# FFN expert phase: second gathered item transposed on the tensor engine, plane splitting moved to GpSimd, and scalar, vector and sync work reordered

A Trainium2 kernel in raw Bass, reviewed for correctness before it was run.

## The reference

~~~python
import numpy as np
import jax
import jax.numpy as jnp
def _softmax(x, axis=-1):
    return jax.nn.softmax(x, axis=axis)
def _gelu(x):
    return jax.nn.gelu(x, approximate=True)
def _silu(x):
    return jax.nn.silu(x)
def _sigmoid(x):
    return jax.nn.sigmoid(x)
def _layernorm(x, axis=-1, eps=1e-05):
    m = jnp.mean(x, axis=axis, keepdims=True)
    v = jnp.var(x, axis=axis, keepdims=True)
    return (x - m) / jnp.sqrt(v + eps)
def _scatter_add(tgt, idx, src, axis=0):
    return tgt.at[idx].add(src)
def _segment_sum(src, seg, n):
    return jax.ops.segment_sum(src, seg, n)
kernel_name = 'mk_macaron_d1_jaxref_r4_24a286'
def setup_inputs(seed: int=0):
    np.random.seed(seed)
    _w = jnp.asarray
    def _L0_attn_setup():
        import jax, jax.numpy as jnp
        import numpy as np
        import math
        B, T, D, H = (4, 512, 256, 16)
        HD = D // H
        ROPE_BASE = 10000.0
        def apply_rope(x):
            t, hd = (x.shape[2], x.shape[3])
            half = hd // 2
            theta = 1.0 / ROPE_BASE ** (jnp.arange(0, hd, 2, dtype=jnp.float32) / hd)
            pos = jnp.arange(1, t + 1, dtype=jnp.float32)
            ang = pos[:, None] * theta[None, :]
            ang = jnp.concatenate([ang, ang], axis=-1)
            sin, cos = (jnp.sin(ang), jnp.cos(ang))
            rot = jnp.concatenate([-x[..., half:], x[..., :half]], axis=-1)
            return x * cos[None, None, :, :] + rot * sin[None, None, :, :]
        key = jax.random.key(seed)
        ks = jax.random.split(key, 9)
        s = 1.0 / math.sqrt(D)
        return {'x': jax.random.normal(ks[0], (B, T, D), dtype=jnp.float32), 'Wq': jax.random.normal(ks[1], (D, D), dtype=jnp.float32) * s, 'bq': jax.random.normal(ks[2], (D,), dtype=jnp.float32) * 0.01, 'Wk': jax.random.normal(ks[3], (D, D), dtype=jnp.float32) * s, 'bk': jax.random.normal(ks[4], (D,), dtype=jnp.float32) * 0.01, 'Wv': jax.random.normal(ks[5], (D, D), dtype=jnp.float32) * s, 'bv': jax.random.normal(ks[6], (D,), dtype=jnp.float32) * 0.01, 'Wo': jax.random.normal(ks[7], (D, D), dtype=jnp.float32) * s, 'bo': jax.random.normal(ks[8], (D,), dtype=jnp.float32) * 0.01}
    _L0_attn_in = _L0_attn_setup()
    def _L0_ffn_setup():
        import jax, jax.numpy as jnp
        import numpy as np
        B, S, D = (4, 1024, 256)
        E, F_EXP = (16, 512)
        F_C = 2.0
        F_SH = 512
        key = jax.random.key(seed)
        ks = jax.random.split(key, 8)
        s = 0.02
        return {'hidden_states': jax.random.normal(ks[0], (B, S, D), jnp.float32), 'gate_w': jax.random.normal(ks[1], (E, D), jnp.float32) * s, 'Wg': jax.random.normal(ks[2], (E, F_EXP, D), jnp.float32) * s, 'Wu': jax.random.normal(ks[3], (E, F_EXP, D), jnp.float32) * s, 'Wd': jax.random.normal(ks[4], (E, D, F_EXP), jnp.float32) * s, 'Ws_g': jax.random.normal(ks[5], (F_SH, D), jnp.float32) * s, 'Ws_u': jax.random.normal(ks[6], (F_SH, D), jnp.float32) * s, 'Ws_d': jax.random.normal(ks[7], (D, F_SH), jnp.float32) * s}
    _L0_ffn_in = _L0_ffn_setup()
    _d = {'L0_attn_x': _L0_attn_in['x'], 'L0_attn_Wq': _L0_attn_in['Wq'], 'L0_attn_bq': _L0_attn_in['bq'], 'L0_attn_Wk': _L0_attn_in['Wk'], 'L0_attn_bk': _L0_attn_in['bk'], 'L0_attn_Wv': _L0_attn_in['Wv'], 'L0_attn_bv': _L0_attn_in['bv'], 'L0_attn_Wo': _L0_attn_in['Wo'], 'L0_attn_bo': _L0_attn_in['bo'], 'L0_ffn_gate_w': _L0_ffn_in['gate_w'], 'L0_ffn_Wg': _L0_ffn_in['Wg'], 'L0_ffn_Wu': _L0_ffn_in['Wu'], 'L0_ffn_Wd': _L0_ffn_in['Wd'], 'L0_ffn_Ws_g': _L0_ffn_in['Ws_g'], 'L0_ffn_Ws_u': _L0_ffn_in['Ws_u'], 'L0_ffn_Ws_d': _L0_ffn_in['Ws_d']}
    _x0 = _d['L0_attn_x']
    _d['L0_attn_x'] = jax.random.normal(jax.random.fold_in(jax.random.key(seed), 1), (2, 2048, 256), dtype=_x0.dtype)
    del _x0
    return _d
def reference(L0_attn_x, L0_attn_Wq, L0_attn_bq, L0_attn_Wk, L0_attn_bk, L0_attn_Wv, L0_attn_bv, L0_attn_Wo, L0_attn_bo, L0_ffn_gate_w, L0_ffn_Wg, L0_ffn_Wu, L0_ffn_Wd, L0_ffn_Ws_g, L0_ffn_Ws_u, L0_ffn_Ws_d):
    def _L0_attn_ref(x, Wq, bq, Wk, bk, Wv, bv, Wo, bo):
        import jax, jax.numpy as jnp
        import numpy as np
        import math
        B, T, D, H = (4, 512, 256, 16)
        HD = D // H
        ROPE_BASE = 10000.0
        def apply_rope(x):
            t, hd = (x.shape[2], x.shape[3])
            half = hd // 2
            theta = 1.0 / ROPE_BASE ** (jnp.arange(0, hd, 2, dtype=jnp.float32) / hd)
            pos = jnp.arange(1, t + 1, dtype=jnp.float32)
            ang = pos[:, None] * theta[None, :]
            ang = jnp.concatenate([ang, ang], axis=-1)
            sin, cos = (jnp.sin(ang), jnp.cos(ang))
            rot = jnp.concatenate([-x[..., half:], x[..., :half]], axis=-1)
            return x * cos[None, None, :, :] + rot * sin[None, None, :, :]
        b, t, d = x.shape
        h, hd = (H, HD)
        q = x @ Wq.T + bq
        k = x @ Wk.T + bk
        v = x @ Wv.T + bv
        split = lambda z: z.reshape(b, t, h, hd).transpose(0, 2, 1, 3)
        q, k, v = (split(q), split(k), split(v))
        q = apply_rope(q)
        k = apply_rope(k)
        scale = math.sqrt(hd)
        att = jnp.einsum('bhqd,bhkd->bhqk', q, k) / scale
        mask = jnp.tril(jnp.ones((t, t), dtype=bool))
        att = jnp.where(mask[None, None, :, :], att, -jnp.inf)
        att = jax.nn.softmax(att, axis=-1)
        y = jnp.einsum('bhqk,bhkd->bhqd', att, v)
        y = y.transpose(0, 2, 1, 3).reshape(b, t, d)
        y = y @ Wo.T + bo
        return y
    def _L0_ffn_ref(hidden_states, gate_w, Wg, Wu, Wd, Ws_g, Ws_u, Ws_d):
        import jax, jax.numpy as jnp
        import numpy as np
        B, S, D = (4, 1024, 256)
        E, F_EXP = (16, 512)
        F_C = 2.0
        F_SH = 512
        b, s, d = hidden_states.shape
        e = gate_w.shape[0]
        cap = int(s * F_C / e)
        logits = jnp.einsum('bsd,ed->bse', hidden_states, gate_w)
        scores = jax.nn.softmax(logits, axis=-1).transpose(0, 2, 1)
        topk_w, topk_idx = jax.lax.top_k(scores, cap)
        x_tok = jnp.take_along_axis(hidden_states[:, None, :, :], topk_idx[..., None], axis=2)
        g = jnp.einsum('becd,efd->becf', x_tok, Wg)
        u = jnp.einsum('becd,efd->becf', x_tok, Wu)
        h = jax.nn.gelu(g, approximate=False) * u
        eo = jnp.einsum('becf,edf->becd', h, Wd) * topk_w[..., None]
        offs = (jnp.arange(b) * s)[:, None, None]
        flat_idx = (topk_idx + offs).reshape(-1)
        flat = jnp.zeros((b * s, d), hidden_states.dtype)
        flat = flat.at[flat_idx].add(eo.reshape(-1, d))
        out = flat.reshape(b, s, d)
        gs = jnp.einsum('bsd,fd->bsf', hidden_states, Ws_g)
        us = jnp.einsum('bsd,fd->bsf', hidden_states, Ws_u)
        shared = jnp.einsum('bsf,df->bsd', jax.nn.gelu(gs, approximate=False) * us, Ws_d)
        return out + shared
    x = L0_attn_x
    x = x + 0.5 * _L0_ffn_ref(_layernorm(x, axis=-1), L0_ffn_gate_w, L0_ffn_Wg, L0_ffn_Wu, L0_ffn_Wd, L0_ffn_Ws_g, L0_ffn_Ws_u, L0_ffn_Ws_d)
    x = x + _L0_attn_ref(_layernorm(x, axis=-1), L0_attn_Wq, L0_attn_bq, L0_attn_Wk, L0_attn_bk, L0_attn_Wv, L0_attn_bv, L0_attn_Wo, L0_attn_bo)
    x = x + 0.5 * _L0_ffn_ref(_layernorm(x, axis=-1), L0_ffn_gate_w, L0_ffn_Wg, L0_ffn_Wu, L0_ffn_Wd, L0_ffn_Ws_g, L0_ffn_Ws_u, L0_ffn_Ws_d)
    return x
_drawn_inputs = setup_inputs
def setup_inputs(seed=0):
    import zlib
    import numpy as np
    out = dict(_drawn_inputs(seed))
    spreads = {}
    factors = {'L0_attn_bq': 58.644,
     'L0_attn_bk': 64.0,
     'L0_attn_bv': 5.7,
     'L0_attn_bo': 16.242,
     'L0_ffn_gate_w': 8.0,
     'L0_ffn_Wg': 8.0,
     'L0_ffn_Wu': 8.0,
     'L0_ffn_Wd': 8.0,
     'L0_ffn_Ws_g': 4.386,
     'L0_ffn_Ws_u': 5.078,
     'L0_ffn_Ws_d': 4.747}
    for name, (base, spread) in spreads.items():
        noise = np.random.default_rng([zlib.crc32(name.encode()), seed]).standard_normal(out[name].shape)
        drawn = base * np.exp(spread * noise) if base else spread * noise
        out[name] = jnp.asarray(drawn.astype(out[name].dtype))
    for name, factor in factors.items():
        out[name] = (out[name] * factor).astype(out[name].dtype)
    return out
~~~

## The kernel before

This version passed the check below.

Parts that the change does not touch are left out, as marked.

~~~python
import itertools
from contextlib import ExitStack
import numpy as np
B, S, D = 2, 2048, 256
N = B * S
P = 128
NT = N // P
TPB = S // P
NQ = NT // 4
E, F = 16, 512
CAP = S * 2 // E
H, HD = 16, 16
VW = HD + 1
DC = D // P
FC = F // P
ROW = D + E
WQ = 16
EPS = 1e-5
SAFE_NORMS = 14000.0
XQ_AT = 100 * 1024
EARLY = 2
WARM = 16
EO_AT, TRIG_AT = 164 * 1024, 132 * 1024 + 32
LEAD_AT = 16 * 1024
QKV_AT = 216 * 1024
COLUMNS_AT = (32 * 1024, 64 * 1024)
TURNED_EARLY = 3
RAW_AT = 150 * 1024
AHEAD, READY, APART = 4, 7, 6
LOADS = 30
BIASED = 62
TURNED = 16
NBITS = 30
ROWS_RING = 4
# ... lines 35 to 106 left out
class Planner:
    EXP, EXP_ENDS, SCORED, VALUED, FREED = 0.905, 1.03, 0.21, 0.1, 0.08
    DRAIN, KEYS, SCORES, ROWS, VALUES, PIECE = 0.114, 0.12, 0.213, 0.026, 0.427, 0.78
    COPY, ADD, MASK, MASK_IN, MASK_OUT = 3.0, 1.5, 0.65, 0.1, 0.8
    WAITING, LATE, WIDTH, RUN = 0.6, 2.0, 100, 3
# ... lines 112 to 228 left out
class Program:
    def __init__(self, nc, ins, out):
# ... lines 231 to 236 left out
        def dram(name, shape):
            return nc.dram_tensor(name, shape, self.f32, kind="Internal").ap()
# ... lines 239 to 255 left out
    def scope(self):
# ... lines 257 to 259 left out
        st.sb = lambda name, shape, dt=self.f32: st.enter_context(nc.sbuf_tensor(tag + name, shape, dt))
        st.ps = lambda name, shape, dt=self.f32: st.enter_context(nc.psum_tensor(tag + name, shape, dt))
        st.sem = lambda name: st.enter_context(nc.semaphore(tag + name))
# ... lines 263 to 274 left out
    def load_constants(self, st):
# ... lines 276 to 281 left out
        G = P // WQ
# ... lines 283 to 351 left out
        g.tensor_copy(self.powers[:, :], self.bits[:, :])
        g.tensor_copy(self.same_expert[:, :], self.same_raw)
        for tt in range(TPB):
            m = g.tensor_scalar(self.token_of[:, tt, :], self.place.to_broadcast([P, E]), float(tt * P), None, self.ALU.add)
        m.then_inc(self.s_const, 1)
    def ffn(self, x, out, first=0, ready=0, lead=False):
        nc, ALU, ACT, AX, bass = self.nc, self.ALU, self.ACT, self.AX, self.bass
        f32, f32r, bf16 = self.f32, self.f32r, self.bf16
        J, NI, W = NQ, NQ + E, 4 * P
        KN = 6
        with self.scope() as t:
            KB = 1024
            region = lambda name, size: self.region(t, name, size)
            base = nc.sbuf_base + -nc.sbuf_base % 32
            assert base == self.stage_at
            weights_at = [region("weights0", 24 * KB)]
            raw = [t.sb("raw_g", [P, DC, F]), t.sb("raw_u", [P, DC, F])]
            assert nc.sbuf_base == base + COLUMNS_AT[0] and COLUMNS_AT[1] == COLUMNS_AT[0] + 32 * KB
            columns_at = [region(f"columns{h}", 32 * KB) for h in range(2)]
            raw.append(t.sb("raw_d", [P, FC, D]))
            assert nc.sbuf_base == base + XQ_AT
            hidden_at = region("hidden", 32 * KB)
            weights_at.append(region("weights1", 24 * KB))
            XT = [self.columns[h][:, :, :, :] for h in range(2)]
# ... lines 376 to 385 left out
            eo = self.eo
            xr = t.sb("xr", [P, 2, 4, ROW])
            wt = t.sb("wt", [P, 2, 4])
            scores = t.sb("scores", [P, 4, B, 4, E])
            routing_at = region("routing", 10 * KB)
            rows = routing_at("rows", [P, 4, P], f32)
            planes = routing_at("planes", [P, 4, 2 * D], self.u16)
            turned_planes = routing_at("turned_planes", [P, 4, 2, DC, P], self.u16, 4 * KB)
            idx = t.sb("idx", [P, E, B, CAP // P], self.i32)
            st6, mv = t.sb("st6", [P, 2, 4, 6]), t.sb("mv", [P, 2, 4, 2])
# ... lines 396 to 402 left out
            pX, pC = t.ps("pX", [P, W]), t.ps("pC", [P, W])
            spare = xr[:, :, :, :].rearrange("p k q w -> p k (q w)")
            mean = pC[:, 0:2 * 4 * 2].rearrange("p (k j w) -> p k j w", k=2, j=4) if lead else mv
            lg, dif, ex = (spare[:, k, o:o + NT * E].rearrange("p (t e) -> p t e", e=E)
# ... lines 407 to 469 left out
            TE = TPB * E
            G = P // WQ
            NG = E // G
            FAR, ROUND = 4096.0, float(3 << 22)
# ... lines 474 to 476 left out
            TG = 4
            NTG = TPB // TG
# ... lines 479 to 603 left out
            R = J - 2
# ... lines 605 to 617 left out
            def split_hi(a, k, w):
                s_wh.done(a.activation(weight(k, w, 0), raw[w][:, :, :], ACT.Copy))
            def split_lo(eng, k, w, by):
                by.done(eng.tensor_tensor(weight(k, w, 1), raw[w][:, :, :], weight(k, w, 0).bitcast(f32), ALU.subtract))
            def on_sync(sp):
                def load_x(q):
                    s_x[q].done(sp.dma_start(xq(q), xv[q]))
                def load_weight(e, w):
                    s_wl.wait(sp, 3 * (e - 1) + w + 1)
                    s_raw[w].done(sp.dma_start(raw[w][:, :, :], expert_src[w][e]))
                def load_residual(d):
                    s_so[d % 2].wait(sp, d // 2)
                    s_res[d % 2].done(sp.dma_start(eo[:, d % 2, :, :], xv[d]))
                def turn_planes(item):
                    s_planes.wait(sp, item - J)
                    s_joined.wait(sp, DC * (item - J - 1))
                    s_planes_turned.done(sp.dma_start_transpose(turned_planes[:, :, :, :, :].rearrange("p q h c t -> p (q h c) t"),
                                                                planes[:, :, :].rearrange("p q w -> p (q w)")))
                for q in range(J):
                    if q >= first and not ready:
                        load_x(q)
                    if lead and q == 4:
                        self.load_masks(sp)
                for w in range(3):
                    s_raw[w].done(sp.dma_start(raw[w][:, :, :], shared_src[w]))
# ... lines 643 to 657 left out
                load_residual(2)
                load_residual(3)
                load_residual(4)
                load_residual(5)
                load_weight(1, 0)
                load_residual(6)
                load_residual(7)
                load_weight(1, 1)
                load_weight(1, 2)
                turn_planes(J + 1)
                for e in range(2, E):
                    load_weight(e, 0)
                    load_weight(e, 1)
                    turn_planes(J + e)
                    load_weight(e, 2)
                if lead:
                    self.load_projection_weights(sp)
                    s_wl.wait(sp, 3 * E)
                    for k in range(2):
                        s_so[k].wait(sp, J // 2 + 1)
                    for q in range(2):
                        self.counter(f"proj_x_lead{q}", 16).done(sp.dma_start(self.lead_x[q][:, :, :], ov[q]))
                    s_D.wait(sp, 2 * (NI - 1))
                    for k in range(S // W):
# ... lines 682 to 687 left out
            def on_tensor(t_):
                def turn_x(q):
# ... lines 690 to 696 left out
                    if ready and left(q) <= 2:
                        t_.wait_ge(*self.lowered[left(q) - 1])
                    else:
                        s_xl.wait(t_, lowered(left(q)))
                    for j in range(4):
                        for c in range(DC):
                            m = t_.transpose(pT(q, c)[:, j * P:(j + 1) * P], row(q, j, slice(c * P, (c + 1) * P)), self.ident[:, :])
                    s_LT.done(m)
                def logits(q):
                    if ready and q < 2:
                        t_.wait_ge(*self.lowered[q])
                    else:
                        t_.wait_ge(*s_xl.at(lowered(q + 1)))
                    b, r = q // 4, q % 4
                    if ready and r == 0:
# ... lines 712 to 732 left out
                def gu(s, f, hook={}, h=None):
                    i = s - 1
                    n, k, col = number(s, f, h), slot(i), column(i)
                    if f == 0:
                        s_xl.wait(t_, lowered(max(i + 1, J)))
                        if i < J:
                            t_.wait_ge(*s_wls.at(2))
# ... lines 740 to 811 left out
                    s_ev.wait(t_, 2 * d)
                    t_.wait_ge(*s_hl.at(4 * d + 2 * FC - 1))
                    last_row(d, 2, range(FC - 1))
                    t_.wait_ge(*s_hl.at(4 * d + 2 * FC))
                    last_row(d, 2, range(FC - 1, FC))
                    last_row(d, 3, range(FC))
                def turn(item, c):
                    if c == 0:
                        s_rows[item % 2].wait(t_, (item - J) // 2 + 1)
                    for q in range(4):
                        m = t_.transpose(turned(c)[:, q * P:(q + 1) * P], xr[:, item % 2, q, c * P:(c + 1) * P], self.ident[:, :])
                    s_T.done(m)
                if lead:
                    t_.wait_ge(self.s_ident, 16)
                for q in range(J + 2):
                    if (TURNED_EARLY if ready else 0) <= q < J:
                        turn_x(q)
                    if q >= 2:
                        logits(q - 2)
# ... lines 831 to 850 left out
                down(J + 1, 0)
                turn(J, 0)
                turn(J, 1)
                down(J + 1, 1)
                for s in range(J + 1, NI + (2 if lead else 0)):
                    if s <= NI:
                        gu(s, 0)
                        if lead and s == NI:
                            down(s, 0)
                            down(s, 1)
                        gu(s, 1)
                    if s > NI:
                        last_down(NI - 1)
                    elif s > J + 1 and not (lead and s == NI):
                        down(s, 0)
                        down(s, 1)
                    if s <= NI:
                        gu(s, 2)
                        gu(s, 3)
                if not lead:
                    last_item(NI)
# ... lines 872 to 875 left out
            def on_scalar(a):
# ... lines 877 to 888 left out
                        s_LT.wait(a, q - KN + 1)
                    for j in range(4):
                        m = a.activation(xn(q)[:, j, :], xq(q)[:, j, :], ACT.Identity, bias=shift[:, n % 2, j:j + 1],
                                         scale=rstd[:, n % 2, j:j + 1])
                    s_xn.done(m)
                def columns(q):
                    a.wait_ge(*s_LT.at(q + 1))
                    for c in range(DC):
                        s_xh.done(a.activation(XT[0][:, q, c, :], pT(q, c), ACT.Copy))
                def part_planes(item):
                    s_rows[item % 2].wait(a, (item - J) // 2 + 1)
                    s_planes_turned.wait(a, item - J - 1)
                    halves = xr[:, item % 2, :, 0:D].bitcast(self.u16).rearrange("p q (d h) -> p q h d", h=2)
                    s_planes.done(a.activation(planes[:, :, :].rearrange("p q (h d) -> p q h d", h=2), halves, ACT.Copy))
                def join_planes(item):
                    n, col = item - J, column(item)
                    s_planes_turned.wait(a, n)
                    s_U.wait(a, 4 * (item - 1))
                    for c in range(DC):
                        s_joined.done(a.activation(joined[:, col, c, :].bitcast(self.u16).rearrange("p (q t h) -> p q t h", t=P, h=2),
                                                   turned_planes[:, :, :, c, :].rearrange("p q h t -> p q t h"), ACT.Copy))
                    s_joined.wait(a, DC * n)
                    s_xh.part(a.activation(XT[0][:, col, :, :], joined[:, col, :, :], ACT.Copy), DC)
                def gathered(item):
                    s_U.wait(a, 4 * (item - 1))
                    for c in range(DC):
                        s_T.wait(a, 2 * (item - J) + c + 1)
                        s_xh.done(a.activation(XT[0][:, column(item), c, :], turned(c), ACT.Copy))
                def logits_out(b):
                    a.wait_ge(*s_L.at((J // B) * (b + 1)))
                    s_lg.wait(a, b)
                    s_lgT.done(a.activation(lgT, pL(b), ACT.Copy))
                def exps(b):
                    a.wait_ge(*s_dif.at(b + 1))
                    tiles = slice(b * TPB, (b + 1) * TPB)
                    s_ex.done(a.activation(ex[:, tiles, :], dif[:, tiles, :], ACT.Exp))
                def hidden(s, f, h=None):
                    i = s - 1
                    n, cut = number(s, f, h), piece_of(h)
                    a.wait_ge(*s_G.at(n + 1))
                    s_mul.wait(a, n - 1)
                    s_gelu.done(a.activation(gl[:, f % 2, cut], pG(f % 2)[:, cut], ACT.Gelu))
                    a.wait_ge(*s_mul.at(n + 1))
                    if f == 0:
                        s_D.wait(a, 2 * (i - 1))
                    s_hh.done(a.activation(hT[0][:, i % 2, f, cut], hf[:, f % 2, cut], ACT.Copy))
                def split(item, w):
                    s_raw[w].wait(a, item - J + 2)
                    if item == J:
                        a.wait_ge(*s_LT.at(J))
                        for k in range(KN):
                            s_stored[k].wait(a, kept[k])
# ... lines 941 to 972 left out
                a.wait_ge(*s_xn.at(J - ready))
                for s in range(1, NI + 1):
                    if s == NI and not lead:
                        for h in range(2):
                            for f in range(FC):
                                hidden(s, f, h)
                        continue
                    if s == J + 1:
                        gathered(J)
                    if s == J + 1:
                        part_planes(s)
                    if J < s < NI - (2 if lead else 0):
                        split(s, 0)
                        split(s, 1)
                    hidden(s, 0)
                    if lead and s == NI:
                        s_D.wait(a, 2 * (NI - 3))
                        s_wl.wait(a, 3 * E)
                        self.counter("proj_w", 16).wait(a, 2)
                        s_wh.done(a.activation(self.lead_w[0][:, :, :], self.qkv_raw[:, :, :], ACT.Copy))
                    hidden(s, 1)
                    if lead and s == NI - 2:
                        split(s, 2)
                        split(s + 1, 0)
                    if J - 3 <= s < J:
                        split(J, s - J + 3)
                    if J < s < NI:
                        join_planes(s)
                    if J < s < NI - 1:
                        part_planes(s + 1)
                    if J < s < NI - (2 if lead else 0):
                        split(s, 2)
                    if lead and s == NI - 3:
                        split(s + 1, 0)
                        split(s + 1, 1)
                    if lead and s == NI - 2:
                        split(s + 1, 1)
                        split(s + 1, 2)
                    hidden(s, 2)
                    hidden(s, 3)
                if lead:
                    s_mv.wait(a, J + 1)
                    s_std.done(a.activation(std[:, J % 2, :], mv[:, J % 2, :, 1], ACT.Sqrt, bias=self.eps[:, :]))
                    s_shift.wait(a, J + 1)
                    for j in range(4):
                        m = a.activation(self.lead_x[0][:, j, :], self.lead_x[0][:, j, :], ACT.Identity, bias=self.lead[:, 1, j:j + 1],
                                         scale=self.lead[:, 0, j:j + 1])
                    s_xn.done(m)
                    s_xn.wait(a, J + 1)
            def on_vector(v):
# ... lines 1023 to 1053 left out
                def low_columns(q):
                    for c in range(DC):
                        v.wait_ge(*s_xh.at(2 * q + c + 1))
                        s_xl.done(v.tensor_tensor(XT[1][:, q, c, :], pT(q, c), XT[0][:, q, c, :].bitcast(f32), ALU.subtract))
                def softmax_in(b):
                    ts = slice(b * TPB, (b + 1) * TPB)
# ... lines 1060 to 1079 left out
                def side(s, h):
# ... lines 1081 to 1093 left out
                    for step in route_dve.get((s, h), []):
                        step(v)
                def mul(s, f, h=None):
                    n, cut = number(s, f, h), piece_of(h)
                    v.wait_ge(*s_gelu.at(n + 1))
# ... lines 1099 to 1101 left out
                    s_mul.done(v.tensor_tensor(hf[:, f % 2, cut], gl[:, f % 2, cut], pU(f % 2)[:, cut], ALU.mult))
                def low(s, f, h=None):
                    i = s - 1
                    n, cut = number(s, f, h), piece_of(h)
                    v.wait_ge(*s_hh.at(n + 1))
                    s_hl.done(v.tensor_tensor(hT[1][:, i % 2, f, cut], hf[:, f % 2, cut], hT[0][:, i % 2, f, cut].bitcast(f32), ALU.subtract))
                def lower(item):
                    col = column(item)
                    v.wait_ge(*s_xh.at(2 * (item + 1)))
                    s_xl.part(v.tensor_tensor(XT[1][:, col, :, :], joined[:, col, :, :], XT[0][:, col, :, :].bitcast(f32),
                                              ALU.subtract), DC)
                def gathered(item):
                    for c in range(DC):
                        v.wait_ge(*s_xh.at(2 * item + c + 1))
# ... lines 1116 to 1158 left out
                def gate_weights(item):
                    s_ev.wait(v, 2 * (item - 1))
                    by_weight = xr[:, item % 2, :, :].rearrange("p q w -> p w q")
                    if mixed(item):
                        for h, (e, b) in enumerate(parts(item)):
# ... lines 1164 to 1166 left out
                    s_wt.done(m)
                def split(item, w):
                    s_wh.wait(v, 3 * (item - J) + w + 1)
                    split_lo(v, slot(item), w, s_wl)
# ... lines 1171 to 1187 left out
                def last_steps(s):
# ... lines 1189 to 1192 left out
                    if s == NI - 3:
                        split(s, 0)
                    mul(s, 0)
                    if s == NI:
                        low(s, 0)
                        evacuate(s, 0)
                        self.counter("proj_w", 16).wait(v, 2)
# ... lines 1200 to 1202 left out
                        evacuate(s, 1)
                    mul(s, 1)
                    if s == NI - 2:
                        split(s, 2)
                    if s < NI:
                        low(s, 0)
                    low(s, 1)
                    if s == NI - 2:
                        split(s + 1, 0)
                    if s < NI:
                        lower(s)
                        if s < NI - 1:
                            split(s if s == NI - 3 else s + 1, 1)
                        evacuate(s, 0)
                        evacuate(s, 1)
                        gate_weights(s)
                        if s < NI - 1:
                            split(s if s == NI - 3 else s + 1, 2)
                    if s == NI - 3:
                        split(s + 1, 0)
                    mul(s, 2)
                    if s == NI - 3:
                        split(s + 1, 1)
                    if s == NI:
                        low(s, 2)
                    mul(s, 3)
                    if s < NI:
                        low(s, 2)
                    low(s, 3)
                if ready:
                    statistics(J - 1)
# ... lines 1234 to 1256 left out
                for s in range(1, J + 1):
                    side(s, "b")
                    mul(s, 0)
                    if s == 1:
                        v.wait_ge(*s_turned.at(1))
                        s_rowed.done(v.tensor_copy(rows[:, :, :], pX[:, :].rearrange("p (j k) -> p j k", k=P)))
                        v.wait_ge(*s_rowed.at(1))
                    side(s, "c")
                    mul(s, 1)
                    side(s, "d")
                    if s == 1:
                        side(s, "f")
                    low(s, 0)
                    low(s, 1)
                    side(s, "e")
                    if s == J:
# ... lines 1273 to 1278 left out
                    side(s, "g")
                    mul(s, 2)
                    side(s + 1, "a")
                    mul(s, 3)
                    low(s, 2)
                    low(s, 3)
                    if s in (J - 3, J - 1):
                        split(J, (s - J + 3) // 2)
                mul(J, 2)
                low(J, 2)
                side(J, "f")
                mul(J, 3)
                side(J + 1, "a")
                low(J, 3)
                evacuate(J, 0)
                evacuate(J, 1)
                evacuate(J + 1, 0)
                gathered(J)
                evacuate(J + 1, 1)
                gate_weights(J)
                split(J, 2)
                if lead:
                    v.wait_ge(*s_idx.at(1))
                    v.tensor_copy(self.last_rows[:, :, :], idx[:, E - 2:E, 1, :])
                for s in range(J + 1, NI + 2):
                    if lead and s >= NI - 3:
                        last_steps(s)
                        continue
                    if s >= NI:
                        if s == NI:
                            last_item(s)
                        continue
                    split(s, 0)
                    mul(s, 0)
                    mul(s, 1)
                    low(s, 0)
                    low(s, 1)
                    lower(s)
                    split(s, 1)
                    if s > J + 1:
                        evacuate(s, 0)
                        evacuate(s, 1)
                    gate_weights(s)
                    split(s, 2)
                    mul(s, 2)
                    mul(s, 3)
                    low(s, 2)
                    low(s, 3)
            def on_gpsimd(g):
                def gather(item):
                    k, e = item % 2, item - J
                    if e >= 2:
                        if e == 2:
                            s_T.wait(g, DC)
                        s_planes.wait(g, e - 2)
                        s_wt.wait(g, e - 1)
                    self.settle(g)
                    for q in range(4):
                        s_rows[k].part(g.indirect_dma_start(xr[:, k, q, :], None, self.table[:, :],
                                                            bass.IndirectOffsetOnAxis(place_of(item, q), 0)), 16)
                def scatter(item):
                    k, e = item % 2, item - J
                    if e == 0:
                        for n_ in range(2):
                            s_so[n_].wait(g, J // 2)
                    elif item == NI - 1:
                        for n_ in range(2):
                            s_so[n_].wait(g, J // 2 + 1)
                    else:
                        s_sc[1 - k].wait(g, (e - 1) // 2 + 1)
                    for q in range(4):
                        if lead and item == NI - 3 and q == 2:
                            s_sc[k].wait(g, e // 2 + 0.5)
                        if item == NI - 1 and q == 2:
                            s_sc[1 - k].wait(g, (e - 1) // 2 + 0.5)
                        if item == NI - 1:
                            g.wait_ge(*s_evq.at(q + 1))
                            self.settle(g)
                        elif q % 2 == 0:
                            g.wait_ge(*s_ev.at(2 * item + q // 2 + 1))
                            self.settle(g)
# ... lines 1360 to 1397 left out
                        g.wait_ge(*s_idx.at(1))
                        g.wait_ge(*s_scores.at(1))
                        for k in range(KN):
                            s_stored[k].wait(g, kept[k])
                        gather(J)
                        gather(J + 1)
                for s in range(J + 1, NI + 1 if lead else NI + 2):
                    if J + 1 < s + 1 < NI and s > J:
                        gather(s + 1)
                    if s > J + 1:
                        scatter(s - 2)
        return {"sync": on_sync, "tensor": on_tensor, "scalar": on_scalar, "vector": on_vector, "gpsimd": on_gpsimd}
    def projections(self, st, x):
        nc, ALU, ACT, bass, AX = self.nc, self.ALU, self.ACT, self.bass, self.AX
        f32, f32r, bf16, sig = self.f32, self.f32r, self.bf16, self.counter
        J, W, KS = NQ, 4 * P, ROWS_RING
        with self.scope() as t:
            w = self.lead_w
            assert nc.sbuf_base + -nc.sbuf_base % 32 == self.stage_at + TRIG_AT
# ... lines 1417 to 1428 left out
            turns = [turn_pair[:, 0, :, :], turn_pair[:, 1, :, :], turn_last[:, :, :]]
            both = self.rows_at("halves", [P, KS, 2, 2, W], f32r)
            half = [both[:, :, h, :, :] for h in range(2)]
            squares = t.sb("squares", [P, 6, W], bf16)
# ... lines 1433 to 1445 left out
            def scattered(eng):
                for k in range(2):
                    eng.wait_ge(*s_sent[k].at(0))
                    eng.wait_ge(*s_late[k].at(1))
            s_T, s_Q, s_V, s_N, s_tt = (sig("proj_pe_" + n_) for n_ in ("T", "Q", "V", "N", "top"))
            s_std, s_xn, s_xh, s_sq, s_hi, s_ve = (sig("proj_act_" + n_) for n_ in ("std", "xn", "xh", "sq", "hi", "v"))
            s_set, s_st6, s_mv, s_rstd, s_shift, s_xl, s_turn, s_norm, s_top, s_flag = (
                sig("proj_dve_" + n_) for n_ in ("set", "stats", "mv", "rstd", "shift", "xl", "turn", "norm", "top", "flag"))
            s_y, s_lo = (sig("proj_pool_" + n_) for n_ in ("y", "lo"))
            s_last, s_last_y = sig("proj_dve_lo"), sig("proj_dve_y")
            POOL_LOW = 2 * J - 4
            FILL = 24
            REST_AFTER = ((6, 0), (6, 1), (6, 1), (7, 0))
            HEAD_AFTER = ((4, 0), (4, 1), (5, 0), (5, 1))
# ... lines 1460 to 1463 left out
            def on_sync(sp):
                def load(q):
                    if q == 3:
                        s_T.wait(sp, 2)
                    else:
                        s_xn.wait(sp, q - 2)
# ... lines 1470 to 1503 left out
            def on_tensor(t_):
                def turn(q):
                    t_.wait_ge(*s_xn.at(q + 1))
                    for c in range(DC):
                        s_xl.wait(t_, 2 * (q - 1) + c + 1)
                        for j in range(4):
                            m = t_.transpose(pX[:, c, j * P:(j + 1) * P], xn[:, q % 2, j, c * P:(c + 1) * P], self.ident[:, :])
                        s_T.done(m)
                def rows(n):
                    q, k = n // 4, n % 4
                    t_.wait_ge(*s_xl.at(2 * (q + 1)))
                    s_sq.wait(t_, n - 2)
                    s_turn.wait(t_, n - 2)
# ... lines 1517 to 1521 left out
                def first_rows():
# ... lines 1523 to 1527 left out
                    for c in range(DC):
                        t_.wait_ge(*s_xl.at(c + 1))
                        m = t_.matmul(pQ[:, 0, :], w[0][:, c, cols], xT[1][:, 0, c, :], start=False, stop=c == DC - 1)
                    s_Q.done(m)
                def values(q, halves=range(2)):
                    for r in halves:
                        s_ve.wait(t_, 2 * (q - 1) + r + 1)
# ... lines 1535 to 1577 left out
            def on_scalar(a):
# ... lines 1579 to 1582 left out
                def normalize(q):
                    s_shift.wait(a, q)
                    s_T.wait(a, 2 * (q - 1))
                    for j in range(4):
                        m = a.activation(xn[:, q % 2, j, :], xq(q)[:, j, :], ACT.Identity, bias=shift[:, q % 2, j:j + 1],
                                         scale=rstd[:, q % 2, j:j + 1])
                    s_xn.done(m)
                def columns(q):
                    s_V.wait(a, 2 * (q - 1))
                    for c in range(DC):
                        a.wait_ge(*s_T.at(2 * q + c + 1))
                        s_xh.done(a.activation(xT[0][:, q % 2, c, :], pX[:, c, :], ACT.Copy))
                def square(n):
# ... lines 1596 to 1598 left out
                    s_sq.done(a.activation(squares[:, n % 6, :], pQ[:, n % 3, :], ACT.Square, bias=bias[:, n % 4:n % 4 + 1]))
                def high(n):
                    a.wait_ge(*(s_y.at(n + 1) if n < 2 * J - 1 else s_last_y.at(1)))
                    self.s_rows[n % KS].wait(a, n // KS)
                    s_hi.done(a.activation(half[0][:, n % KS, :, :], turns[n % 3][:, 0:2, :], ACT.Copy))
                def value(q, halves=range(2)):
                    for r in halves:
                        a.wait_ge(*s_V.at(2 * q + r + 1))
# ... lines 1607 to 1638 left out
            def on_vector(v):
# ... lines 1640 to 1692 left out
                for q in range(J):
# ... lines 1694 to 1703 left out
                    if q % 2 == 0 and q >= 2:
                        largest(q - 1)
                def low(n):
                    v.wait_ge(*s_hi.at(n + 1))
                    s_last.done(v.tensor_tensor(half[1][:, n % KS, :, :], turns[n % 3][:, 0:2, :],
# ... lines 1709 to 1728 left out
            def on_gpsimd(g):
# ... lines 1730 to 1743 left out
                def turned(n):
# ... lines 1745 to 1747 left out
                    s_y.done(g.tensor_tensor(turns[k][:, 1, :], turns[k][:, 1, :], turns[k][:, 3, :], ALU.add))
                def low(n):
                    g.wait_ge(*s_hi.at(n + 1))
                    s_lo.done(g.tensor_tensor(half[1][:, n % KS, :, :], turns[n % 3][:, 0:2, :],
# ... lines 1752 to 1764 left out
    def exact_shift(self):
        nc, ALU, ACT, bass, AX = self.nc, self.ALU, self.ACT, self.bass, self.AX
        KR, NEG = 3 * HD, -1e30
        OFF = S - P
        with self.scope() as t:
# ... lines 1770 to 1793 left out
            def on_sync(sp):
                def run(sp):
                    sp.wait_ge(*self.s_kept.at(2 * NQ))
                    sp.wait_ge(*self.s_last.at(2 * NQ - self.POOL_LOW))
                    for n in range(ROWS_RING):
                        self.s_rows[n].wait(sp, self.stored(2 * NQ, n))
                    for pair in range(2):
                        self.s_ld[0][pair].wait(sp, 1)
                    def head(b, h):
# ... lines 1803 to 1806 left out
                        sp.dma_start(self.shift.rearrange("h c (t p) -> h t c p", p=P)[h],
                                     halves[:, :, :].bitcast(self.f32)).then_inc(s_st, 16)
                    heads(sp, head)
                    sp.wait_ge(s_st, 16 * B * H)
# ... lines 1811 to 1868 left out
    def load_head(self, sp, g, hh, cols, loaded):
        k, pair, base = g % 2, hh // 2, 64 * (hh % 2)
        if hh == 0:
            for n in range(ROWS_RING):
                self.s_rows[n].wait(sp, self.stored(2 * NQ // B if g < 4 else 2 * NQ, n))
        head = g * 4 + hh
        for a_, dst in enumerate((self.sq, self.sk)):
# ... lines 1876 to 1885 left out
    def attention(self, x, out):
        nc, ALU, ACT, bass = self.nc, self.ALU, self.ACT, self.bass
        f32, f32r, sig = self.f32, self.f32r, self.counter
        NG, GH = B * H // 4, 4
        QB = S // 512
        KR = 3 * HD + 2
        GB = NG // B
        NR = 4
        RING = 3
        FILLED = 0
        with self.scope() as t:
# ... lines 1897 to 1925 left out
            NU = len(units)
# ... lines 1927 to 1961 left out
            NW = slot[-1] + 1
# ... lines 1963 to 2016 left out
            def on_sync(sp):
# ... lines 2018 to 2029 left out
                for n in range(ROWS_RING):
                    self.s_rows[n].wait(sp, self.stored(2 * NQ, n))
                for m in range(4):
                    residual(m)
# ... lines 2034 to 2177 left out
            def on_scalar(a):
                a.wait_ge(*self.s_turned.at(4 * NQ))
                for u, (kind, a_, b_) in enumerate(units):
# ... lines 2181 to 2190 left out
                    else:
                        if a_ >= 2:
                            s_O.wait(a, max(item_no[a_ - 2, "cut", c] for c in ((1, 3), (1, 3), (2,))[b_]) + 1)
                        to = prs[:, (a_ + 1) % 2, 2 * b_:2 * b_ + 2, :]
                    s_exp.done(a.activation(to, pS[:, u % RING, :, :], ACT.Exp, scale=HD ** -0.5))
# ... lines 2196 to 2219 left out
            def on_vector(v):
                blocks_of = lambda a_: a_.rearrange("p (k d) -> p k d", d=2 * HD)
                flat = lambda a_: a_.rearrange("p k d -> p (k d)")
                def turn(j, part=slice(0, 512)):
                    v.wait_ge(*s_O.at(final[j] + 1))
                    s_y.wait(v, j)
                    s_copy.done(v.transpose(tO[:, part], pO[:, j % 2, part]))
                def heads_of(j, part=slice(0, 16), again=0):
                    g, qb = blocks[j]
                    c = (g % GB) // 2
                    if j == 0:
                        for k in range(ROWS_RING):
                            self.s_rows[k].wait(v, self.stored(2 * NQ, k))
                    if g >= GB:
                        v.wait_ge(*s_yq.at(split_no[qb, c] + 1))
# ... lines 2235 to 2238 left out
                    s_y.done(v.tensor_tensor(yb[:, c, qb, part, of:of + HD], blocks_of(tO[:, :])[:, part, 0:HD],
                                             rs[:, j % 2, part].unsqueeze(2).to_broadcast([P, part.stop - part.start, HD]), ALU.mult))
                def split(m, c, part=slice(0, 512), again=0):
                    k = split_no[m, c]
                    if k >= 1:
# ... lines 2244 to 2391 left out
def layout(inputs):
# ... lines 2393 to 2403 left out
    HF = HD // 2
# ... lines 2405 to 2423 left out
def kernel(**inputs):
# ... lines 2425 to 2429 left out
    ins = {n: nc.dram_tensor(n, a.shape, mybir.dt.from_np(a.dtype), kind="ExternalInput").ap()
           for n, a in arrays.items()}
    out = nc.dram_tensor("out", [N, D], mybir.dt.float32, kind="ExternalOutput").ap()
# ... lines 2433 to 2436 left out
~~~

## The change

The change takes load off ScalarE in the expert steps of the FFN. The second gathered item (`BY_PE = J + 1`) is now transposed on TensorE like the first, so the DMA-transpose pipeline starts one item later. The split of gathered rows into 16-bit planes moves from ScalarE to GpSimd, for items 11 to 23 in the middle of a scatter. GELU and high-part rounding become separate calls, so the weight splits fill the wait between them, and VectorE's order and the sync queue's load order are adjusted to match.

~~~diff
--- before.py
+++ after.py
@@ -357,8 +357,9 @@
     def ffn(self, x, out, first=0, ready=0, lead=False):
         nc, ALU, ACT, AX, bass = self.nc, self.ALU, self.ACT, self.AX, self.bass
         f32, f32r, bf16 = self.f32, self.f32r, self.bf16
         J, NI, W = NQ, NQ + E, 4 * P
+        BY_PE = J + 1
         KN = 6
         with self.scope() as t:
             KB = 1024
             region = lambda name, size: self.region(t, name, size)
@@ -628,10 +629,10 @@
                 def load_residual(d):
                     s_so[d % 2].wait(sp, d // 2)
                     s_res[d % 2].done(sp.dma_start(eo[:, d % 2, :, :], xv[d]))
                 def turn_planes(item):
-                    s_planes.wait(sp, item - J)
-                    s_joined.wait(sp, DC * (item - J - 1))
+                    s_planes.wait(sp, item - BY_PE)
+                    s_joined.wait(sp, DC * (item - BY_PE - 1))
                     s_planes_turned.done(sp.dma_start_transpose(turned_planes[:, :, :, :, :].rearrange("p q h c t -> p (q h c) t"),
                                                                 planes[:, :, :].rearrange("p q w -> p (q w)")))
                 for q in range(J):
                     if q >= first and not ready:
@@ -663,14 +664,12 @@
                 load_residual(6)
                 load_residual(7)
                 load_weight(1, 1)
                 load_weight(1, 2)
-                turn_planes(J + 1)
                 for e in range(2, E):
-                    load_weight(e, 0)
-                    load_weight(e, 1)
+                    for w in range(3):
+                        load_weight(e, w)
                     turn_planes(J + e)
-                    load_weight(e, 2)
                 if lead:
                     self.load_projection_weights(sp)
                     s_wl.wait(sp, 3 * E)
                     for k in range(2):
@@ -817,8 +816,10 @@
                     last_row(d, 3, range(FC))
                 def turn(item, c):
                     if c == 0:
                         s_rows[item % 2].wait(t_, (item - J) // 2 + 1)
+                    if item > J:
+                        s_xl.wait(t_, lowered(item - 1) + c + 1)
                     for q in range(4):
                         m = t_.transpose(turned(c)[:, q * P:(q + 1) * P], xr[:, item % 2, q, c * P:(c + 1) * P], self.ident[:, :])
                     s_T.done(m)
                 if lead:
@@ -858,8 +859,11 @@
                         if lead and s == NI:
                             down(s, 0)
                             down(s, 1)
                         gu(s, 1)
+                    if s == BY_PE:
+                        turn(s, 0)
+                        turn(s, 1)
                     if s > NI:
                         last_down(NI - 1)
                     elif s > J + 1 and not (lead and s == NI):
                         down(s, 0)
@@ -894,15 +898,10 @@
                 def columns(q):
                     a.wait_ge(*s_LT.at(q + 1))
                     for c in range(DC):
                         s_xh.done(a.activation(XT[0][:, q, c, :], pT(q, c), ACT.Copy))
-                def part_planes(item):
-                    s_rows[item % 2].wait(a, (item - J) // 2 + 1)
-                    s_planes_turned.wait(a, item - J - 1)
-                    halves = xr[:, item % 2, :, 0:D].bitcast(self.u16).rearrange("p q (d h) -> p q h d", h=2)
-                    s_planes.done(a.activation(planes[:, :, :].rearrange("p q (h d) -> p q h d", h=2), halves, ACT.Copy))
                 def join_planes(item):
-                    n, col = item - J, column(item)
+                    n, col = item - BY_PE, column(item)
                     s_planes_turned.wait(a, n)
                     s_U.wait(a, 4 * (item - 1))
                     for c in range(DC):
                         s_joined.done(a.activation(joined[:, col, c, :].bitcast(self.u16).rearrange("p (q t h) -> p q t h", t=P, h=2),
@@ -922,13 +921,18 @@
                     a.wait_ge(*s_dif.at(b + 1))
                     tiles = slice(b * TPB, (b + 1) * TPB)
                     s_ex.done(a.activation(ex[:, tiles, :], dif[:, tiles, :], ACT.Exp))
                 def hidden(s, f, h=None):
-                    i = s - 1
+                    gelu(s, f, h)
+                    high(s, f, h)
+                def gelu(s, f, h=None):
                     n, cut = number(s, f, h), piece_of(h)
                     a.wait_ge(*s_G.at(n + 1))
                     s_mul.wait(a, n - 1)
                     s_gelu.done(a.activation(gl[:, f % 2, cut], pG(f % 2)[:, cut], ACT.Gelu))
+                def high(s, f, h=None):
+                    i = s - 1
+                    n, cut = number(s, f, h), piece_of(h)
                     a.wait_ge(*s_mul.at(n + 1))
                     if f == 0:
                         s_D.wait(a, 2 * (i - 1))
                     s_hh.done(a.activation(hT[0][:, i % 2, f, cut], hf[:, f % 2, cut], ACT.Copy))
@@ -978,37 +982,46 @@
                                 hidden(s, f, h)
                         continue
                     if s == J + 1:
                         gathered(J)
-                    if s == J + 1:
-                        part_planes(s)
-                    if J < s < NI - (2 if lead else 0):
-                        split(s, 0)
-                        split(s, 1)
+                    if J < s < NI:
+                        own_weights = s < NI - (2 if lead else 0)
+                        gelu(s, 0)
+                        if own_weights:
+                            split(s, 0)
+                        high(s, 0)
+                        gelu(s, 1)
+                        if own_weights:
+                            split(s, 1)
+                        high(s, 1)
+                        if lead and s == NI - 2:
+                            split(s, 2)
+                            split(s + 1, 0)
+                        if s == BY_PE:
+                            gathered(s)
+                        else:
+                            join_planes(s)
+                        if own_weights:
+                            split(s, 2)
+                        if lead and s == NI - 3:
+                            split(s + 1, 0)
+                            split(s + 1, 1)
+                        if lead and s == NI - 2:
+                            split(s + 1, 1)
+                            split(s + 1, 2)
+                        gelu(s, 2)
+                        high(s, 2)
+                        hidden(s, 3)
+                        continue
                     hidden(s, 0)
                     if lead and s == NI:
                         s_D.wait(a, 2 * (NI - 3))
                         s_wl.wait(a, 3 * E)
                         self.counter("proj_w", 16).wait(a, 2)
                         s_wh.done(a.activation(self.lead_w[0][:, :, :], self.qkv_raw[:, :, :], ACT.Copy))
                     hidden(s, 1)
-                    if lead and s == NI - 2:
-                        split(s, 2)
-                        split(s + 1, 0)
                     if J - 3 <= s < J:
                         split(J, s - J + 3)
-                    if J < s < NI:
-                        join_planes(s)
-                    if J < s < NI - 1:
-                        part_planes(s + 1)
-                    if J < s < NI - (2 if lead else 0):
-                        split(s, 2)
-                    if lead and s == NI - 3:
-                        split(s + 1, 0)
-                        split(s + 1, 1)
-                    if lead and s == NI - 2:
-                        split(s + 1, 1)
-                        split(s + 1, 2)
                     hidden(s, 2)
                     hidden(s, 3)
                 if lead:
                     s_mv.wait(a, J + 1)
@@ -1209,11 +1222,11 @@
                     low(s, 1)
                     if s == NI - 2:
                         split(s + 1, 0)
                     if s < NI:
-                        lower(s)
                         if s < NI - 1:
                             split(s if s == NI - 3 else s + 1, 1)
+                        lower(s)
                         evacuate(s, 0)
                         evacuate(s, 1)
                         gate_weights(s)
                         if s < NI - 1:
@@ -1307,36 +1320,43 @@
                     if s >= NI:
                         if s == NI:
                             last_item(s)
                         continue
+                    mul(s, 0)
                     split(s, 0)
-                    mul(s, 0)
+                    low(s, 0)
                     mul(s, 1)
-                    low(s, 0)
+                    split(s, 1)
                     low(s, 1)
-                    lower(s)
-                    split(s, 1)
-                    if s > J + 1:
+                    if s == BY_PE:
+                        gathered(s)
+                    else:
                         evacuate(s, 0)
+                        lower(s)
                         evacuate(s, 1)
                     gate_weights(s)
                     split(s, 2)
                     mul(s, 2)
+                    low(s, 2)
                     mul(s, 3)
-                    low(s, 2)
                     low(s, 3)
             def on_gpsimd(g):
                 def gather(item):
                     k, e = item % 2, item - J
                     if e >= 2:
-                        if e == 2:
-                            s_T.wait(g, DC)
-                        s_planes.wait(g, e - 2)
+                        if item - 2 <= BY_PE:
+                            s_T.wait(g, DC * (e - 1))
+                        s_planes.wait(g, item - 2 - BY_PE)
                         s_wt.wait(g, e - 1)
                     self.settle(g)
                     for q in range(4):
                         s_rows[k].part(g.indirect_dma_start(xr[:, k, q, :], None, self.table[:, :],
                                                             bass.IndirectOffsetOnAxis(place_of(item, q), 0)), 16)
+                def part_planes(item):
+                    s_rows[item % 2].wait(g, (item - J) // 2 + 1)
+                    s_planes_turned.wait(g, item - BY_PE - 1)
+                    halves = xr[:, item % 2, :, 0:D].bitcast(self.u16).rearrange("p q (d h) -> p q h d", h=2)
+                    s_planes.done(g.tensor_copy(planes[:, :, :].rearrange("p q (h d) -> p q h d", h=2), halves))
                 def scatter(item):
                     k, e = item % 2, item - J
                     if e == 0:
                         for n_ in range(2):
@@ -1346,8 +1366,10 @@
                             s_so[n_].wait(g, J // 2 + 1)
                     else:
                         s_sc[1 - k].wait(g, (e - 1) // 2 + 1)
                     for q in range(4):
+                        if q == 2 and item + 3 < NI:
+                            part_planes(item + 3)
                         if lead and item == NI - 3 and q == 2:
                             s_sc[k].wait(g, e // 2 + 0.5)
                         if item == NI - 1 and q == 2:
                             s_sc[1 - k].wait(g, (e - 1) // 2 + 0.5)
@@ -1403,8 +1425,10 @@
                         gather(J + 1)
                 for s in range(J + 1, NI + 1 if lead else NI + 2):
                     if J + 1 < s + 1 < NI and s > J:
                         gather(s + 1)
+                    if s == BY_PE:
+                        part_planes(s + 1)
                     if s > J + 1:
                         scatter(s - 2)
         return {"sync": on_sync, "tensor": on_tensor, "scalar": on_scalar, "vector": on_vector, "gpsimd": on_gpsimd}
     def projections(self, st, x):
~~~

## The check

The check is the build for the chip, then a run in the instruction-level simulator with its race detector on. The run must end, and the outputs must be finite and agree with the reference within bounds. The ways it can end:

A. it passes
B. a data race: two accesses to the same memory (SBUF, PSUM or DRAM) that nothing orders, a PSUM bank conflict among them
C. a semaphore race: a wait that different increments can meet, or an increment or clear that is not ordered with a wait and can change what the wait sees
D. deadlock or hang: instructions wait on each other for ever, whether the build finds the cycle, the simulator stops, or the run times out
E. NaN or inf turns up in an output or on the way
F. wrong values: finite, but they differ from the reference by more than the check allows
G. a read of memory that was never written or still holds another tile's data, or an access out of bounds
H. the build refuses the kernel: no space, an operand or instruction that the hardware rules do not allow, or a check of the builder such as low-precision accumulation
I. the chip stops the program with an error

## The review, before the run

Constants: J=8, NI=24, BY_PE=9, DC=2. Item 8 and now item 9 go through `turn`; items 10 to 23 go through planes.

**`turned(c)` PSUM, used twice now.** `turn(9, c)` waits `lowered(8) + c + 1`, which is VectorE's `gathered(8)` for that c. That instruction waited on `s_xh`, so ScalarE's read is covered too. `gu(9,0)` has already waited for `lowered(9)`. ScalarE waits `s_T` 3 and 4 for item 9, and PE produces exactly those. `gathered(9)` on VectorE waits `s_xh` 19 and 20, after item 8's 17 and 18. The definition of `turned` is not shown. If it aliased `pG` or `pU`, a turn between `gu(9,1)` and `gu(9,2)` would collide. The per-item formulas in `turn` and `gathered`, and the banks `pX` and `pC`, point to dedicated banks. This place deserves the least trust.

**`xr` halves.**
- `gather(10)` waits `s_T` 2 and `s_wt` 1. `gather(11)` waits `s_T` 4 and `s_wt` 2.
- `gather(12)` waits `s_planes` 1, which is `part_planes(10)`, and `s_wt` 3.
- `gate_weights` shows no row wait of its own. It still follows `gathered(9)` or `lower(s)`, each ordered behind `s_rows`.
- No second gather shares an `s_rows` semaphore with one nobody has waited for.

**`planes` and `turned_planes`.**
- `part_planes(i)` waits `s_planes_turned` i-10 before it overwrites `planes`.
- `turn_planes(i)` waits `s_planes` i-9 and `s_joined` 2(i-10).
- `join_planes(i)` waits `s_planes_turned` i-9.
- Parts: item 10 at s=9, then 11 to 23 from `scatter(8)` to `scatter(20)`, 14 in all. Sync turns e=2 to 15, 14 in all. Joins cover 10 to 23, also 14.
- `rows` shares bytes with `planes`. GpSimd passes `s_idx` before any gather, so routing has finished with it.

**Deadlock in a normal step.** GpSimd in loop s blocks in `part_planes(s+1)` for `gather(s+1)` and `turn_planes(s)`. The latter follows `load_weight(s-8, 2)`, which needs `split_lo(s-1, 2)` from the step before. `part_planes(s)` sits behind `evacuate(s-1,0)`. That evacuation needs PE's `down(s-1,0)` and older scatters, and nothing from item s. VectorE's `low(s,0)` before `mul(s,1)` is safe: ScalarE issues `high(s,0)` before `gelu(s,1)`, and that gelu needs only `mul(s-1,3)`.

**Deadlock in the lead tail.** At s=22 VectorE waits for `split(23,1)` before `lower(22)`. ScalarE reaches it after `join_planes(22)`. Its load follows `turn_planes(22)`, which needs `part_planes(22)` behind `evacuate(21,0)`. If the split must wait for `gu(22,3)`, PE needs only gelu and mul of pieces 0 and 1, all already issued. `part_planes(23)` waits for `evacuate(22,0)`, after `lower(22)`. Sync issues all of `load_weight(15, w)` before `turn_planes(23)`, so `split(23,2)` does not depend on that part. No cycle closes.

**Order of counts.** `s_wh` and `s_wl` both run (21,0..2), (22,0), (22,1), (22,2), (23,0..2). `s_mul`, `s_hh` and `s_hl` stay in number order. `s_xl` gains two per item whether by `done` or `part`.

**`wt`, `eo`, `hf`, `hT`.** Both evacuations still precede `gate_weights(s)`. Step 9 has none, as before, because they ran ahead of the loop. The new mul/low order only reads `hf` earlier, and `high` keeps its `s_D` wait.

**Shapes and rules.** The plane copy uses the access patterns the activation used, with three free dimensions in SBUF, so GpSimd's lack of PSUM access (the Trainium skill, "GPSIMD Engine Reference") does not matter. Every uint16 survives even an fp32 path. The fp32 transpose is the one item 8 already takes. No tile changed size, and only one transpose stream exists, on sync.

Chances: A 0.87, B 0.04, C 0.01, D 0.04, E 0.005, F 0.015, G 0.005, H 0.01, I 0.005.

Forecast: A

## The result

The version passed the check. It also gave the right result on a Trainium2 chip.

## Which parts matter

Each of these was run through the same check:

- the change without its part at lines 1311 to 1333 (from `split(s, 0)`) of the kernel before: read memory that it had not written, or went out of bounds ("RuntimeError: Attempt to read data for sbuf tensor columns1_joined_102_103 (id: 45) accessed memory that's potentially conflicting with /   - columns1_tok_134_135 (line 252, ")

## Why

**The column buffer of item 9.** This is the place that a run decides. With J = 8, `BY_PE` is 9. ScalarE runs `gathered(9)` in place of `join_planes(9)`. It copies `turned(c)` into `XT[0]` and writes nothing to `joined`.

VectorE must therefore take the low part from PSUM as well, which is the branch `if s == BY_PE: gathered(s)`. The part left out in the run, lines 1311 to 1333, holds this branch, the order around it and also the changed waits of `gather` on GpSimd. Without it, the old VectorE loop ran `lower(s)` with no branch, s = 9 included. That instruction reads `joined[:, col, :, :]`, which nothing has filled for item 9.

That run stopped on a read of `columns1_joined_102_103` that conflicted with `columns1_tok_134_135`. The message names no item. Item 9 follows from the code, because `join_planes` covers 10 to 23 and item 8 already used `gathered`.

No count would have caught this slip. `gathered(9)` on ScalarE raises `s_xh` to 20, which is what `lower(9)` waits for, and both VectorE forms add two to `s_xl`.

**`turned(c)`, used by items 8 and 9.** TensorE waits `s_xl.wait(t_, lowered(item - 1) + c + 1)`. For item 9 that is VectorE's `gathered(8)` for the same c. VectorE had itself waited there for ScalarE's copy, so both readers are done. In PE program order, `gu(9,0)` already waits for `lowered(9)`, so the new wait costs nothing. With both waits missing, the transposes could overwrite item 8's columns. Not run.

**The halves of `xr`.** `gather(11)` reuses item 9's half and waits `s_T` 4, from `DC * (e - 1)` with e = 3. The old rule tested only `e == 2`. It would have left item 9's transposes without a wait of their own, since `s_planes.wait(g, item - 2 - BY_PE)` asks for 0 there. From `gather(12)` on, that wait asks for `part_planes(10)` and its successors. These waits were left out only together with the VectorE branch, and that run stopped on `joined`, so it says nothing about them.

**`planes` and `turned_planes`.**
- `part_planes(i)` waits for `s_planes_turned` i − 10, so item i − 1 has been turned.
- `turn_planes(i)` waits for `s_planes` i − 9 and `s_joined` 2(i − 10).
- `join_planes(i)` waits for `s_planes_turned` i − 9.

Each covers items 10 to 23, 14 in all. Keeping the old offset J in one of them would ask for one item too many and stall the chain. Not run.

**Circular waits.** In code order, GpSimd's trip s runs `gather(s + 1)`, then the first half of `scatter(s - 2)`, then `part_planes(s + 1)`. That last call waits for sync's `turn_planes(s)`. On sync, `turn_planes(s)` comes after `load_weight(s - 8, 2)`, which needs the low split (s − 1, 2) from VectorE's previous trip. It also needs `part_planes(s)`, which GpSimd issued in trip s − 1. Each link named here goes to an earlier trip or an earlier line.

In the lead tail at s = 22, VectorE's `split(23, 1)` now stands before `lower(22)`. ScalarE issues its half after `join_planes(22)` and before `gelu(22, 2)`, so, as far as the printed lines show, neither engine waits for a later line of the other.

**What is not settled.** One part was left out in a run. Besides the branch for item 9, that part reorders `mul`, `low`, `split` and `evacuate` and changes the waits of `gather`, and the error says nothing about that order or those waits. The waits for `turned`, `xr` and the planes rest on reading and on the clean run of the whole. The banks behind `turned` are in lines left out.

## On a chip

The result was also right on a Trainium2 chip; that one run does not show every interleaving. The Trainium skill's SBUF page says a VectorE instruction with two SBUF inputs, such as `lower`, contends with a GpSimd instruction that reads SBUF. The plane copy now on GpSimd can therefore shift timing, while the page describes blocking and no wrong data.

## The review in hindsight

The forecast was right. The deciding step was pairing the two engines for item 9: "ScalarE waits `s_T` 3 and 4 for item 9, and PE produces exactly those", and then `gathered(9)` on VectorE waiting `s_xh` 19 and 20. Together with the trip-by-trip count of parts, turns and joins, it closed the ring of waits.

There is one real gap. `joined` got no entry of its own, although the run with a part left out shows that the change breaks there when VectorE keeps the old path for item 9. The review says "`s_xl` gains two per item whether by `done` or `part`", which is true. It did not add that equal counts therefore hide a wrong source: `lower(9)` would have met all its waits and read an unfilled column.

The least trust went to possible aliasing of `turned(c)`. No run tested that place alone, and the whole change ran clean.

## What to carry to other kernels

When one item of a pipeline moves to another path, list every engine that handles the item and check that each one reads the buffer the new path fills. Do this apart from the semaphore counts, since both paths may raise them equally: here the run without the VectorE branch failed on the bytes it read. Then shift the base of the waits on counts that the moved item no longer raises (here `s_planes`, `s_planes_turned` and `s_joined`), leave the bases of counts it still raises (here `s_rows`, `s_U` and `s_wt`), and recount each from its first trip.
